# Routing and expert phases: where the fourth batch's second-choice rows are staged, when they are copied, and when expert 3's weights are loaded

A Trainium2 kernel in raw Bass, reviewed for correctness before it was run.

## The reference

~~~python
import numpy as np
import jax
import jax.numpy as jnp
def _softmax(x, axis=-1):
    return jax.nn.softmax(x, axis=axis)
def _gelu(x):
    return jax.nn.gelu(x, approximate=True)
def _silu(x):
    return jax.nn.silu(x)
def _sigmoid(x):
    return jax.nn.sigmoid(x)
def _layernorm(x, axis=-1, eps=1e-05):
    m = jnp.mean(x, axis=axis, keepdims=True)
    v = jnp.var(x, axis=axis, keepdims=True)
    return (x - m) / jnp.sqrt(v + eps)
def _scatter_add(tgt, idx, src, axis=0):
    return tgt.at[idx].add(src)
def _segment_sum(src, seg, n):
    return jax.ops.segment_sum(src, seg, n)
kernel_name = 'mk_seq_preln_d1_jaxref_r4_292138'
def setup_inputs(seed: int=0):
    np.random.seed(seed)
    _w = jnp.asarray
    def _L0_attn_setup():
        import jax, jax.numpy as jnp
        import numpy as np
        DIM = 256
        N_HEADS = 16
        HEAD_DIM = DIM // N_HEADS
        D_LATENT = 64
        B, T = (1, 1024)
        key = jax.random.key(seed)
        ks = jax.random.split(key, 6)
        s = 0.02
        return {'x': jax.random.normal(ks[0], (B, T, DIM), dtype=jnp.float32), 'W_DKV': jax.random.normal(ks[1], (DIM, D_LATENT), dtype=jnp.float32) * s, 'W_UK': jax.random.normal(ks[2], (D_LATENT, DIM), dtype=jnp.float32) * s, 'W_UV': jax.random.normal(ks[3], (D_LATENT, DIM), dtype=jnp.float32) * s, 'W_UQ': jax.random.normal(ks[4], (DIM, DIM), dtype=jnp.float32) * s, 'W_O': jax.random.normal(ks[5], (DIM, DIM), dtype=jnp.float32) * s}
    _L0_attn_in = _L0_attn_setup()
    def _L0_ffn_setup():
        import jax, jax.numpy as jnp
        import numpy as np
        D_MODEL = 256
        D_FF = 512
        NUM_EXPERTS = 8
        TOP_K = 2
        BATCH, SEQ = (2, 512)
        key = jax.random.key(seed)
        ks = jax.random.split(key, 5)
        s = 0.02
        x = jax.random.normal(ks[0], (BATCH, SEQ, D_MODEL), jnp.float32)
        Wr = jax.random.normal(ks[1], (D_MODEL, NUM_EXPERTS), jnp.float32) * s
        temp = jnp.ones((1,), jnp.float32)
        W1 = jax.random.normal(ks[2], (NUM_EXPERTS, D_MODEL, 2 * D_FF), jnp.float32) * s
        b1 = jnp.zeros((NUM_EXPERTS, 2 * D_FF), jnp.float32)
        W2 = jax.random.normal(ks[3], (NUM_EXPERTS, D_FF, D_MODEL), jnp.float32) * s
        b2 = jnp.zeros((NUM_EXPERTS, D_MODEL), jnp.float32)
        return {'x': x, 'Wr': Wr, 'temp': temp, 'W1': W1, 'b1': b1, 'W2': W2, 'b2': b2}
    _L0_ffn_in = _L0_ffn_setup()
    _d = {'L0_attn_x': _L0_attn_in['x'], 'L0_attn_W_DKV': _L0_attn_in['W_DKV'], 'L0_attn_W_UK': _L0_attn_in['W_UK'], 'L0_attn_W_UV': _L0_attn_in['W_UV'], 'L0_attn_W_UQ': _L0_attn_in['W_UQ'], 'L0_attn_W_O': _L0_attn_in['W_O'], 'L0_ffn_Wr': _L0_ffn_in['Wr'], 'L0_ffn_temp': _L0_ffn_in['temp'], 'L0_ffn_W1': _L0_ffn_in['W1'], 'L0_ffn_b1': _L0_ffn_in['b1'], 'L0_ffn_W2': _L0_ffn_in['W2'], 'L0_ffn_b2': _L0_ffn_in['b2']}
    _x0 = _d['L0_attn_x']
    _d['L0_attn_x'] = jax.random.normal(jax.random.fold_in(jax.random.key(seed), 1), (4, 1024, 256), dtype=_x0.dtype)
    del _x0
    return _d
def reference(L0_attn_x, L0_attn_W_DKV, L0_attn_W_UK, L0_attn_W_UV, L0_attn_W_UQ, L0_attn_W_O, L0_ffn_Wr, L0_ffn_temp, L0_ffn_W1, L0_ffn_b1, L0_ffn_W2, L0_ffn_b2):
    def _L0_attn_ref(x, W_DKV, W_UK, W_UV, W_UQ, W_O):
        import jax, jax.numpy as jnp
        import numpy as np
        DIM = 256
        N_HEADS = 16
        HEAD_DIM = DIM // N_HEADS
        D_LATENT = 64
        B, T = (1, 1024)
        b, t, d = x.shape
        h, hd = (N_HEADS, HEAD_DIM)
        c_kv = x @ W_DKV
        k = (c_kv @ W_UK).reshape(b, t, h, hd)
        v = (c_kv @ W_UV).reshape(b, t, h, hd)
        q = (x @ W_UQ).reshape(b, t, h, hd)
        scale = 1.0 / jnp.sqrt(jnp.asarray(hd, x.dtype))
        scores = jnp.einsum('bqhd,bkhd->bhqk', q, k) * scale
        causal = jnp.tril(jnp.ones((t, t), dtype=bool))
        scores = jnp.where(causal, scores, jnp.asarray(-jnp.inf, scores.dtype))
        probs = jax.nn.softmax(scores, axis=-1)
        ctx = jnp.einsum('bhqk,bkhd->bqhd', probs, v).reshape(b, t, d)
        return ctx @ W_O
    def _L0_ffn_ref(x, Wr, temp, W1, b1, W2, b2):
        import jax, jax.numpy as jnp
        import numpy as np
        D_MODEL = 256
        D_FF = 512
        NUM_EXPERTS = 8
        TOP_K = 2
        BATCH, SEQ = (2, 512)
        B, S, D = x.shape
        xf = x.reshape(-1, D)
        logits = xf @ Wr / temp
        topw, topi = jax.lax.top_k(logits, TOP_K)
        topw = jax.nn.softmax(topw, axis=-1)
        out = jnp.zeros_like(xf)
        for e in range(NUM_EXPERTS):
            h = xf @ W1[e] + b1[e]
            a, g = jnp.split(h, 2, axis=-1)
            y = a * jax.nn.silu(g) @ W2[e] + b2[e]
            we = jnp.sum(jnp.where(topi == e, topw, 0.0), axis=-1, keepdims=True)
            out = out + y * we
        return out.reshape(B, S, D)
    x = L0_attn_x
    x = x + _L0_attn_ref(_layernorm(x, axis=-1), L0_attn_W_DKV, L0_attn_W_UK, L0_attn_W_UV, L0_attn_W_UQ, L0_attn_W_O)
    x = x + _L0_ffn_ref(_layernorm(x, axis=-1), L0_ffn_Wr, L0_ffn_temp, L0_ffn_W1, L0_ffn_b1, L0_ffn_W2, L0_ffn_b2)
    return x
_drawn_inputs = setup_inputs
def setup_inputs(seed=0):
    import zlib
    import numpy as np
    out = dict(_drawn_inputs(seed))
    spreads = {'L0_ffn_b1': (0.0, 0.8), 'L0_ffn_b2': (0.0, 0.8)}
    factors = {'L0_attn_W_DKV': 8.0,
     'L0_attn_W_UK': 8.0,
     'L0_attn_W_UV': 8.0,
     'L0_attn_W_UQ': 8.0,
     'L0_attn_W_O': 8.0,
     'L0_ffn_W1': 3.029,
     'L0_ffn_W2': 3.007}
    for name, (base, spread) in spreads.items():
        noise = np.random.default_rng([zlib.crc32(name.encode()), seed]).standard_normal(out[name].shape)
        drawn = base * np.exp(spread * noise) if base else spread * noise
        out[name] = jnp.asarray(drawn.astype(out[name].dtype))
    for name, factor in factors.items():
        out[name] = (out[name] * factor).astype(out[name].dtype)
    return out
~~~

## The kernel before

This version passed the check below.

Parts that the change does not touch are left out, as marked.

~~~python
import math
from contextlib import ExitStack
import concourse.bass as bass
from concourse import mybir
F32 = mybir.dt.float32
F32R = mybir.dt.float32r
BF16 = mybir.dt.bfloat16
I32 = mybir.dt.int32
ALU = mybir.AluOpType
ACT = mybir.ActivationFunctionType
AX = mybir.AxisListType
P = 128
BATCH, SEQ, D = 4, 1024, 256
NTOK = BATCH * SEQ
DC = D // P
LAT = 64
HEADS, HD = 16, 16
QUAD = 4
NQUAD = BATCH * HEADS // QUAD
CHUNK = 512
NCHUNK = NTOK // CHUNK
TPC = CHUNK // P
QT = SEQ // P
EPS = 1e-5
SCALE = HD ** -0.5
EXPERTS, TOP, FF = 8, 2, 512
FC = FF // P
PARTS = 3
RUNS = [(0, 0, 3), (3 * HD, 0, 2), (5 * HD, 0, 1)]
STACK = 6 * HD
MAXROWS = STACK + PARTS
MASKED = -3.0e38
LOW, HIGH = 16512, 229344
BYTES = {F32: 4, F32R: 4, I32: 4, BF16: 2}
# ... lines 35 to 50 left out
def project_phase(nc, block, life, dram, stacks, room, x, w_dkv, w_uk, w_uv, w_uq):
    with ExitStack() as ctx:
        def sb(name, shape, dt=F32):
            return room(name, shape, dt)
        def ps(name, shape, dt=F32):
            return ctx.enter_context(nc.psum_tensor(name, shape, dt))
        def sem(name):
            return life.enter_context(nc.semaphore(name))
# ... lines 59 to 200 left out
        def _(act):
            def turned(n, c):
                act.wait_ge(xT_ps_ok, n + 1)
                nc.scalar.activation(xnT[c][:].rearrange("p c n -> p (c n)"), tv_ps[:], ACT.Copy).then_inc(xnT_ok, 1)
            def first(n, c, s):
                act.wait_ge(qk_ps_ok[s], n + 1)
                act.wait_ge(part_out[s][c], (rounds(n, c) + 1) * 16)
                nc.scalar.activation(part[s][c][:, :, (0, 2)[s], :], qk_ps[s][:], ACT.Copy).then_inc(part1_ok[s], 1)
            def second(n, c, s):
                act.wait_ge(rest_ok[s], n + 2)
                nc.scalar.activation(part[s][c][:, :, 1, :], rest[s][c][:], ACT.Copy).then_inc(part2_ok[s], 1)
            def leave_v(n, c):
                act.wait_ge(v_ps_ok, n + 1)
                act.wait_ge(v_st[c], (rounds(n, c) + 1) * 16)
                nc.scalar.activation(v_out[c][:].rearrange("p t d -> p (t d)"), tv_ps[:], ACT.Copy).then_inc(v_ok, 1)
            def step(n, c, left):
                first(n, c, 0)
# ... lines 218 to 316 left out
RING = 4
EARLY_STACKS = 2
STACKS_AT = 5
LOADS = 2 * len(RUNS)
HALF = 512
PER_HALF = HALF // P
UNITS = QT + PER_HALF
TOTAL = NQUAD * UNITS
PER_QUAD = UNITS * QUAD
PROB_BLOCKS = [(0, 0), (3, 0), (1, 0), (2, 0), (0, 1), (7, 1), (1, 1), (6, 1), (2, 1), (5, 1), (3, 1), (4, 1)]
MAX_BLOCKS = [(4, 0), (2, 0), (5, 0), (6, 1), (3, 0), (0, 0), (7, 1), (4, 1), (6, 0), (1, 0), (7, 0), (5, 1)]
HALF_DONE = [max(u for u, (_, half) in enumerate(PROB_BLOCKS) if half == h) + 1 for h in range(2)]
STACKS_BYTES = 2048 + 2 * 2048 + 2 * 4096 + 2 * RING * 8192 + 256
ATTENTION_BYTES = 42304
class Stacks:
    def __init__(self, nc, life, sb, dram):
# ... lines 333 to 342 left out
        self.const0 = life.enter_context(nc.semaphore("b_const0"))
        self.const_ok = life.enter_context(nc.semaphore("b_const_ok"))
        self.ones_ok = life.enter_context(nc.semaphore("b_ones_ok"))
        self.ok = [life.enter_context(nc.semaphore(f"b_stack_ok{w}")) for w in range(RING)]
        self.v_ok = [life.enter_context(nc.semaphore(f"b_v_in_ok{w}")) for w in range(2)]
# ... lines 348 to 360 left out
    EARLY_ONES, ONES = 2, 2 + RING
# ... lines 362 to 373 left out
W_RING = 4
W1_COLS = DC * 2 * FF
W_COLS = W1_COLS + FC * D
PIECE = 256
PIECES = W_COLS // PIECE
W_ORDER = (3, 4, 5, 6, 7, 2, 0, 1)
W_STAGES = 3
W_KEPT = EXPERTS - W_STAGES
W_LOAD_AT = (1, 2, 4, 6, 7, 9, 10, 12)
W_STORE_AT = (4, 6, 8, 9, 11)
SPLIT_FIRST, SPLIT_UNITS = UNITS, 20
class Weights:
    def __init__(self, nc, life, room, dram, w1, w2):
        self.nc, self.dram, self.w1, self.w2 = nc, dram, w1, w2
        self.ring = room("w_ring", [P, W_RING, 2, W_COLS], F32R)
        self.raw = room.beside("w_ring", "w_raw", [P, W_RING, 2, W_COLS])
        self.raw_ok = [life.enter_context(nc.semaphore(f"w_raw_ok{n}")) for n in range(W_STAGES)]
        self.stored = [life.enter_context(nc.semaphore(f"w_stored{n}")) for n in range(W_STAGES)]
        self.high_ok = life.enter_context(nc.semaphore("w_high_ok"))
        self.split_ok = life.enter_context(nc.semaphore("w_split_ok"))
        self.parts_in = [life.enter_context(nc.semaphore(f"w_parts_in{n}")) for n in range(2)]
    def load(self, sp, k):
        e, n = W_ORDER[k], k % W_STAGES
        if k >= W_STAGES:
            sp.wait_ge(self.stored[n], 32 * (k // W_STAGES))
        to = self.raw[:, n, 1, :]
        sp.dma_start(to[:, 0:W1_COLS].rearrange("p (c n) -> p c n", c=DC),
                     self.w1[e].rearrange("(c p) n -> p c n", p=P)).then_inc(self.raw_ok[n], 16)
        sp.dma_start(to[:, W1_COLS:W_COLS].rearrange("p (f n) -> p f n", f=FC),
                     self.w2[e].rearrange("(f p) n -> p f n", p=P)).then_inc(self.raw_ok[n], 16)
    def split(self, pool, k, piece):
        n, cols = k % W_STAGES, slice(piece * PIECE, (piece + 1) * PIECE)
        if piece == 0:
            pool.wait_ge(self.raw_ok[n], 32 * (k // W_STAGES + 1))
        self.nc.gpsimd.tensor_copy(self.ring[:, n, 0, cols], self.raw[:, n, 1, cols]).then_inc(self.high_ok, 1)
        pool.wait_ge(self.high_ok, k * PIECES + piece + 1)
        self.nc.gpsimd.tensor_tensor(self.ring[:, n, 1, cols], self.raw[:, n, 1, cols],
                                     self.ring[:, n, 0, cols].bitcast(F32), ALU.subtract).then_inc(self.split_ok, 1)
    def split_at(self, pool, unit):
# ... lines 413 to 416 left out
    def store(self, sp, k):
        n = k % W_STAGES
        sp.wait_ge(self.split_ok, (k + 1) * PIECES)
        for part in range(2):
            sp.dma_start(self.dram["w_parts"][W_ORDER[k] - W_STAGES, part],
                         self.ring[:, n, part, :].bitcast(F32)).then_inc(self.stored[n], 16)
    def load_parts(self, sp, e, layer):
        cols = (slice(0, W1_COLS), slice(W1_COLS, W_COLS))[layer]
        for part in range(2):
            sp.dma_start(self.ring[:, e % W_RING, part, cols].bitcast(F32),
                         self.dram["w_parts"][e - W_STAGES, part, :, cols]).then_inc(self.parts_in[layer], 16)
def prob_unit(u):
    j, half = PROB_BLOCKS[u]
# ... lines 430 to 439 left out
def attention_phase(nc, block, life, dram, stacks, projected, room, banks, route, weights):
    NM, NS = 4, 3
    NP = 16
    LEAD = UNITS + 4
    COMBINE_STEPS = 5
    TURN = 2
    LAG = 2
    HT = QUAD * QT
    DIAGONALS = QUAD * QT
# ... lines 449 to 460 left out
    def sem(name):
        return life.enter_context(nc.semaphore(name))
# ... lines 463 to 493 left out
    def _(sp):
# ... lines 495 to 505 left out
        for g in range(NQUAD + 2):
# ... lines 507 to 514 left out
            if g in W_STORE_AT:
                weights.store(sp, W_STORE_AT.index(g))
            if g in W_LOAD_AT:
                weights.load(sp, W_LOAD_AT.index(g))
            if g == NQUAD - 1:
                route.sync_first(sp)
# ... lines 521 to 533 left out
    def _(pool):
# ... lines 535 to 546 left out
        for unit in range(TOTAL):
            g, u = divmod(unit, UNITS)
            if u == PER_HALF and g + 1 < NQUAD:
                v_copy(g + 1)
            weights.split_at(pool, unit)
            if unit == ROOT_AT:
                route.inverse_root(pool)
# ... lines 554 to 606 left out
    def _(act):
        def acc_copy(g, half):
# ... lines 609 to 611 left out
            nc.scalar.activation(ctx_out[g % 2][:, half * HALF:(half + 1) * HALF], acc_ps[:],
                                 ACT.Copy).then_inc(acc_out[half], 1)
        def rows_copy(g):
            act.wait_ge(rows_ps_ok, g + 1)
            if g >= 2:
                act.wait_ge(rows_in[(g - 2) % RING], 16 * PARTS * ((g - 2) // RING + 1))
            nc.scalar.activation(max_rows[g % 2][:], turned_ps(g), ACT.Copy).then_inc(rows_ok, 1)
        for unit in range(-LEAD, TOTAL):
            if turned_at(unit + LEAD) is not None:
# ... lines 621 to 716 left out
BT = SEQ // P
REGION = NTOK + P
ROW_W, ROW_ID, ROW = D, D + 1, D + 2
SLOT_TILES = (TOP * NTOK + EXPERTS * (P - 1)) // P
ROW_BUFS = 6
SLOT_UNROLL = 2 * ROW_BUFS
SLOT_LEAD = 2 + (SLOT_TILES - 2) % SLOT_UNROLL
AHEAD = 3
TABLE = SLOT_TILES + AHEAD
AHEAD_OF = 1
SEGMENTS = EXPERTS + 1
MOST = NTOK // P
OUT_ROWS = NTOK + P
PAIRS = BT // 2
SCALES = DC * SEQ // CHUNK
BIG = 3.0e38
# ... lines 733 to 737 left out
NARROW = [(kind, b, t) for kind, b in (("project", 0), ("turn", 0), ("project", 1)) for t in range(PAIRS)]
INVERT_AT = (9 * UNITS + PER_HALF, 13 * UNITS + PER_HALF)
ROOT_AT = TOTAL - 12
POWER_AT = TOTAL - 6
SCATTER_AT = range(TOTAL - 6, TOTAL - 2)
class Route:
    def __init__(self, nc, life, early, freed, low, bias, banks, dram, x, w_o, w_r, temp, b_dram, weights, loaded,
                 second_row, out):
        def sem(name):
            return life.enter_context(nc.semaphore(name))
        def two(make, name, *rest):
            return [make(f"{name}{p}", *rest) for p in range(2)]
        self.nc, self.banks, self.dram, self.out = nc, banks, dram, out
        self.sources = x, w_o, w_r, temp, b_dram
        self.weights, self.bias, self.loaded = weights, bias, loaded
        self.xnT = [freed("c_xnT0", [P, 2, DC, P])]
        self.wo = freed("c_wo", [P, DC, D])
        self.xnT.append(freed("c_xnT1", [P, 2, DC, P]))
        self.heads = freed("c_heads", [P, DC, SEQ])
        self.last_heads = weights.raw[:, W_STAGES, 0, 0:DC * SEQ].rearrange("p (c n) -> p c n", c=DC)
        self.selectors = weights.raw[:, W_STAGES, 1, 0:BT * D].rearrange("p (t n) -> p t n", t=BT)
        self.x2 = [freed("c_x2_0", [P, BT, D])]
        self.scale = freed("c_scale", [P, DC, SEQ])
        self.x2.append(freed("c_x2_1", [P, BT, D]))
        self.same = freed.beside("c_heads", "r_same", [1, TABLE])
        self.row_of_tile = freed.beside("c_wo", "r_row_of_tile", [1, TABLE])
        self.passed = freed.beside("c_scale", "r_passed", [P, TABLE, SEGMENTS])
        self.first_row = [early("c_first_row0", [P, BT, ROW]), low("c_first_row1", [P, BT, ROW])]
        self.second_row = [low("c_second_row0", [P, BT, ROW]), second_row]
        self.pad_row = low("r_pad_row", [P, ROW])
        self.ident = early("m_ident", [P, P])
        self.tile_expert = early("m_tile_expert", [1, TABLE], I32)
        self.tile_row = early("m_tile_row", [1, TABLE], I32)
        self.fresh = early("m_fresh", [1, TABLE], I32)
        self.tiles_done = early("m_tiles_done", [1, SEGMENTS], I32)
        self.wr = early("c_wr", [P, DC, EXPERTS])
        self.temp_in = early("c_temp", [P, 1])
        self.inv_temp = early("c_inv_temp", [P, 1])
        self.den_in = two(early, "c_den_in", [P, P])
        self.inv_den = early("c_inv_den", [P, P])
        self.tile_level = early.beside("c_den_in1", "m_tile_level", [1, TABLE], I32)
        self.tile_f = early.beside("c_den_in0", "r_tile_f", [P, TABLE])
        self.jumped = self.fresh[:].bitcast(F32)
        self.stats = early("c_stats", [P, BT, 6])
        self.mean_var = early("c_mv", [P, BT, 2])
        self.var_eps = early("c_var_eps", [P, BT])
        self.inv_var = early("c_inv_var", [P, BT])
        self.root = early("c_root", [P, BT])
        self.newton = early("c_newton", [P, BT])
        self.rstd = early("c_rstd", [P, BT])
        self.shift = early("c_shift", [P, BT])
        self.minus_half = early("c_minus_half", [P, BT])
        tokens = [P, BT, EXPERTS]
        self.order = early("r_order", tokens)
        self.logits = early("r_logits", tokens)
        self.rank = early("r_rank", tokens)
        self.second = early("r_second", tokens)
# ... lines 795 to 848 left out
        self.xn_ok = sem("c_xn_ok")
        self.copy_ok = sem("c_copy_ok")
        self.xnT_ps_ok = sem("c_xnT_ps_ok")
        self.xnT_ok = sem("c_xnT_ok")
# ... lines 853 to 858 left out
        self.first_in_slot = two(sem, "r_first_in_slot")
        self.second_in_slot = sem("r_second_in_slot")
        self.second_ok = sem("r_second_ok")
        self.pad_row_ok = sem("r_pad_row_ok")
# ... lines 863 to 938 left out
    def sync(self, sp):
# ... lines 940 to 950 left out
        self.store_x2(sp, 3)
        sp.wait_ge(self.second_in_slot, 16 * BT * 2)
        for e in range(EXPERTS):
            for n in range(2):
# ... lines 955 to 962 left out
    def rows_written(self, eng, batches):
        for p in range(2):
            eng.wait_ge(self.first_in_slot[p], 16 * BT * ((batches + 1 - p) // 2))
        eng.wait_ge(self.second_in_slot, 16 * BT * batches)
    def pads_written(self, eng):
        eng.wait_ge(self.spare_st, 16 * (2 + EXPERTS))
# ... lines 969 to 997 left out
        pool.wait_ge(self.root_chain, 3)
        nc.gpsimd.tensor_tensor(newton[:], newton[:], var_eps[:], ALU.mult).then_inc(self.root_chain, 1)
        pool.wait_ge(self.root_chain, 4)
        nc.gpsimd.tensor_scalar(newton[:], newton[:], -0.5, 1.5, ALU.mult, ALU.add).then_inc(self.root_chain, 1)
        pool.wait_ge(self.root_chain, 5)
        nc.gpsimd.tensor_tensor(self.rstd[:], root[:], newton[:], ALU.mult).then_inc(self.rstd_ok, 1)
    def scatter(self, pool, b, k, row, done, these=range(BT)):
        pool.wait_ge(self.slot_ok, TOP * b + k + 1)
        for t in these:
            to = bass.IndirectOffsetOnAxis(ap=self.slot[b % 2][:, k, t:t + 1], axis=0)
            self.nc.gpsimd.indirect_dma_start(out=self.dram["rows"], out_offset=to, in_=row[:, t, :],
                                              in_offset=None).then_inc(done, 16)
    def first_scatter(self, pool, these):
        self.scatter(pool, 0, 0, self.first_row[0], self.first_in_slot[0], these)
    def gpsimd(self, pool):
        nc, pad_row = self.nc, self.pad_row
        pool.wait_ge(self.first_in_slot[0], 16 * BT)
        nc.gpsimd.tensor_copy(self.first_row[0][:, :, ROW_W], self.second_weight[0][:]).then_inc(self.second_ok, 1)
        pool.wait_ge(self.second_ok, 1)
        self.scatter(pool, 0, 1, self.first_row[0], self.second_in_slot)
        for p in range(2):
            pool.wait_ge(self.ctx_st[p], 32 * (NQUAD // 2))
        nc.gpsimd.memset(pad_row[:], 0.0).then_inc(self.zeroed, 1)
        pool.wait_ge(self.zeroed, 7)
        nc.gpsimd.iota(pad_row[:, ROW_ID:ROW].bitcast(I32), [[0, 1]], base=NTOK,
                       channel_multiplier=1).then_inc(self.pad_row_ok, 1)
        for b in range(1, BATCH):
            self.scatter(pool, b, 0, self.first_row[b % 2], self.first_in_slot[b % 2])
            second_row = self.second_row[b == 1]
            pool.wait_ge(self.second_in_slot, 16 * BT * b)
            nc.gpsimd.tensor_copy(second_row[:, :, ROW_W], self.second_weight[b % 2][:]).then_inc(self.second_ok, 1)
            nc.gpsimd.tensor_copy(second_row[:, :, ROW_ID].bitcast(I32), self.token_id[b % 2][:]).then_inc(
                self.second_ok, 1)
            pool.wait_ge(self.second_ok, 2 * b + 1)
            pool.wait_ge(self.copy_ok, b)
            self.scatter(pool, b, 1, second_row, self.second_in_slot)
    def invert(self, dve, b):
        dve.wait_ge(self.den_in_ok[b % 2], 16 * (b // 2 + 1))
        if b:
            dve.wait_ge(self.inv_den_st, 16 * b)
        self.nc.vector.reciprocal(self.inv_den[:], self.den_in[b % 2][:]).then_inc(self.inv_den_ok, 1)
    def vector(self, dve):
        nc = self.nc
        done = [0]
        top, one_hot, rank, key = self.top, self.one_hot, self.rank, self.key
        start, base, place, running = self.start, self.base, self.place, self.running
        def then(ins):
            done[0] += 1
            ins.then_inc(self.step, 1)
            dve.wait_ge(self.step, done[0])
        def wide(ap, n=EXPERTS):
            return ap.unsqueeze(2).to_broadcast([P, ap.shape[1], n])
        def scale_heads(b):
            dve.wait_ge(self.heads_in_ok, 16 * (b + 1))
            dve.wait_ge(self.scale_in_ok, 16 * DC * (b + 1))
            for k in range(SCALES):
                half = slice(k // DC * CHUNK, (k // DC + 1) * CHUNK)
# ... lines 1055 to 1098 left out
        def first_normalise():
            x2, row = self.x2[0], self.first_row[0]
            dve.wait_ge(self.rstd_ok, 1)
            for t in range(PAIRS + 1):
# ... lines 1103 to 1144 left out
        def slots(b):
            first_row, power, total, token_f = self.first_row[b % 2], self.power, self.total, self.token_f
            if b == 3:
                dve.wait_ge(self.second_in_slot, 16 * BT * 2)
            then(nc.vector.tensor_tensor(base[:], self.region[:], start[:], ALU.add))
            nc.vector.tensor_copy(first_row[:, :, ROW_ID].bitcast(I32), token_f[:])
            nc.vector.tensor_copy(self.token_id[b % 2][:], token_f[:])
            then(nc.vector.tensor_scalar(token_f[:], token_f[:], float(SEQ), None, ALU.add))
# ... lines 1153 to 1165 left out
            then(nc.vector.reciprocal(total[:], total[:]))
            nc.vector.tensor_copy(first_row[:, :, ROW_W], total[:])
            nc.vector.tensor_tensor(self.second_weight[b % 2][:], power[:], total[:], ALU.mult)
            for k in range(TOP):
# ... lines 1170 to 1242 left out
        first_normalise()
        scale_heads(1)
        choose(0)
        slots(0)
        residual(1)
        moments(1)
        scale_heads(2)
        shift(1)
        residual(2)
        moments(2)
        scale_last_heads()
        choose(1)
        slots(1)
        filled_by_two()
        shift(2)
        residual(3)
        moments(3)
        shift(3)
        choose(2)
        slots(2)
        full_tiles()
        choose(3)
        slots(3)
        pad_slots()
        tables()
    def exponent(self, act, b):
        act.wait_ge(self.gap_ok, b + 1)
        self.nc.scalar.activation(self.power[:], self.gap[:], ACT.Exp).then_inc(self.power_ok, 1)
    def last_copy(self, act):
        act.wait_ge(self.second_in_slot, 16 * BT * 3)
        self.nc.scalar.activation(self.second_row[0][:, :, 0:D], self.first_row[1][:, :, 0:D],
                                  ACT.Copy).then_inc(self.copy_ok, 1)
    def scalar(self, act):
        nc = self.nc
        def copy(b):
            nc.scalar.activation(self.second_row[b == 1][:, :, 0:D], self.first_row[b % 2][:, :, 0:D],
                                 ACT.Copy).then_inc(self.copy_ok, 1)
        def root(b):
            act.wait_ge(self.inv_var_ok, b)
            nc.scalar.activation(self.root[:], self.inv_var[:], ACT.Sqrt).then_inc(self.root_ok, 1)
        def normalise(b, evacuated):
            act.wait_ge(self.shift_ok, b)
            if b >= 2:
                act.wait_ge(self.first_in_slot[b % 2], 16 * BT * (b // 2))
                if b == 2:
                    act.wait_ge(self.second_in_slot, 16 * BT)
            for i in range(BT):
                last = nc.scalar.activation(self.first_row[b % 2][:, i, 0:D], self.x2[b % 2][:, i, :], ACT.Identity,
                                            bias=self.shift[:, i:i + 1], scale=self.rstd[:, i:i + 1])
                if i % 2:
                    last.then_inc(self.xn_ok, 1)
                    if i >= 3 and evacuated:
                        evacuate(b, i // 2 - 1)
            if evacuated:
                evacuate(b, PAIRS - 1)
        def evacuate(b, t):
            act.wait_ge(self.xnT_ps_ok, b * PAIRS + t + 1)
            nc.scalar.activation(self.xnT[t % 2][:].rearrange("p t c n -> p (t c n)"), self.turn_bank(b, t)[:],
                                 ACT.Copy).then_inc(self.xnT_ok, 1)
        act.wait_ge(self.pv_ok, TOTAL)
        root(1)
        normalise(1, True)
        self.exponent(act, 1)
        root(2)
        copy(1)
        normalise(2, True)
        root(3)
        normalise(3, False)
        self.exponent(act, 2)
        for t in range(PAIRS):
            evacuate(3, t)
        copy(2)
        self.exponent(act, 3)
    def narrow_bank(self, kind, b, t):
        return self.ring[NARROW.index((kind, b, t)) % len(self.ring)]
    def project_bank(self, b, t):
        return self.narrow_bank("project", b, t) if b < 2 else self.wide[t]
    def turn_bank(self, b, t):
        return self.turn_ps[t % 2] if b else self.narrow_bank("turn", 0, t)
    def narrow_free(self, pe, item):
        n = NARROW.index(item) - len(self.ring)
        if n >= 0:
            kind, b, t = NARROW[n]
            pe.wait_ge(self.x2_ok if kind == "project" else self.xnT_ok, b * PAIRS + t + 1)
    def project(self, pe, b, t):
        if b == 0 and t == 0:
            pe.wait_ge(self.small_in, 48)
        pe.wait_ge(self.heads_ok, b * SCALES + (2 * t * P // CHUNK + 1) * DC)
        if b < 2:
            self.narrow_free(pe, ("project", b, t))
        else:
            pe.wait_ge(self.x2_ok, (b - 1) * PAIRS + (t + 1 if b > 2 else PAIRS))
        for i in range(2):
            for c in range(DC):
                last = self.nc.tensor.matmul(self.project_bank(b, t)[:, i * D:(i + 1) * D],
                                             self.heads_of(b)[:, c, (2 * t + i) * P:(2 * t + i + 1) * P],
                                             self.wo[:, c, :], start=(c == 0), stop=(c == DC - 1))
        last.then_inc(self.proj_ok, 1)
    def turn(self, pe, b, t):
        pe.wait_ge(self.xn_ok, b * PAIRS + t + 1)
        if b == 0:
# ... lines 1344 to 1346 left out
        for i in range(2):
            for c in range(DC):
                last = self.nc.tensor.transpose(self.turn_bank(b, t)[:, (i * DC + c) * P:(i * DC + c + 1) * P],
                                                self.first_row[b % 2][:, 2 * t + i, c * P:(c + 1) * P],
                                                self.ident[:])
        last.then_inc(self.xnT_ps_ok, 1)
# ... lines 1353 to 1422 left out
def expert_phase(nc, block, life, route, weights, dram, room, banks, bias, loaded, out):
    def sb(name, shape, dt=F32):
        return room(name, shape, dt)
    def sem(name):
        return life.enter_context(nc.semaphore(name))
    ident, tile_expert, tile_row = route.ident, route.tile_expert, route.tile_row
    U, B = SLOT_UNROLL, ROW_BUFS
    LOOPS = (SLOT_TILES - SLOT_LEAD) // U
    rows = [sb(f"e_rows{n}", [P, ROW]) for n in range(B)]
    rowsT = [[sb(f"e_rowsT_{part}{n}", [P, D], F32R) for n in range(2)] for part in ("hi", "lo")]
    g_sum = [sb(f"e_g_sum{n}", [P, FF]) for n in range(2)]
# ... lines 1434 to 1462 left out
    w1_ready = sem("e_w1_ready")
    w2_ready = sem("e_w2_ready")
    def steps(eng, step):
        for n in range(SLOT_LEAD):
            step(n, n, n)
        with eng.Fori(0, LOOPS) as it:
            for t in range(SLOT_LEAD, SLOT_LEAD + U):
                step(it * U + t, t, None)
        for n in range(SLOT_TILES, SLOT_TILES + 3):
            step(n, n, n)
    def cycle(n, c, back=0, of=B):
        if isinstance(n, int):
            return (n - back) // of
        return (n - c) // of + (c - back) // of
    def entry(table, n):
        return table[0:1, n:n + 1] if isinstance(n, int) else table[0:1, bass.ds(n, 1)]
    @block.sync
    def _(sp):
        def done(e):
            n = e - W_RING + 1
            return sp.value_load(route.tiles_done[0:1, n:n + 1], min_val=0, max_val=SLOT_TILES)
        sp.sem_inc(landed, 1)
        sp.wait_ge(weights.split_ok, EXPERTS * PIECES)
        sp.sem_inc(w1_ready, W_STAGES)
        sp.sem_inc(w2_ready, W_STAGES)
        route.rows_written(sp, BATCH - 1)
        sp.sem_inc(landed, 1)
        route.store_pads(sp)
        for layer in range(2):
            weights.load_parts(sp, W_STAGES, layer)
        route.rows_written(sp, BATCH)
        route.pads_written(sp)
        sp.sem_inc(landed, 1)
        sp.wait_ge(weights.parts_in[0], 32)
        sp.sem_inc(w1_ready, 1)
        sp.wait_ge(weights.parts_in[1], 32)
        sp.sem_inc(w2_ready, 1)
        for e in range(W_RING, EXPERTS):
            sp.wait_ge(a_ok, done(e) + 1)
            weights.load_parts(sp, e, 0)
            if e == EXPERTS - 1:
                sp.wait_ge(y_ps_ok, done(W_RING) + 1)
                weights.load_parts(sp, W_RING, 1)
            sp.wait_ge(weights.parts_in[0], 32 * (e - W_RING + 2))
            sp.sem_inc(w1_ready, 1)
        for e in range(W_RING, EXPERTS):
            if e > W_RING:
                sp.wait_ge(y_ps_ok, done(e) + 1)
                weights.load_parts(sp, e, 1)
            sp.wait_ge(weights.parts_in[1], 32 * (e - W_RING + 2))
            sp.sem_inc(w2_ready, 1)
    @block.gpsimd
    def _(pool):
        def add(n, c):
            looped = not isinstance(n, int)
            if looped or n >= 3:
                fresh = pool.value_load(entry(route.fresh, n), min_val=0, max_val=16)
            pool.wait_ge(y_ok, n + 1 + B)
            pool.sem_inc(turn, 1)
            if looped or n >= 2:
                pool.wait_ge(added[c % 2], cycle(n, c, 0, 2) * 16)
                pool.sem_inc(turn, 1)
# ... lines 1525 to 1544 left out
    def _(dve):
# ... lines 1546 to 1552 left out
        def expert_of(n, c):
            if c not in kept:
                kept[c] = dve.value_load(entry(tile_expert, n), min_val=0, max_val=EXPERTS - 1)
            return kept[c]
        def bias_of(expert, layer, first, width):
            return bias[layer][:, bass.ds(expert, 1), first:first + width].rearrange("p e n -> p (e n)")
        def gated(n, c):
            expert = expert_of(n, c)
# ... lines 1561 to 1574 left out
        def biased(n, c):
            expert = expert_of(n, c)
            if not isinstance(n, int) or n >= B:
                dve.wait_ge(added[(c - B) % 2], (cycle(n, c, B, 2) + 1) * 16)
            nc.vector.tensor_copy(token[c % B][:], rows[c % B][:, ROW_ID:ROW].bitcast(I32))
            dve.wait_ge(y_ps_ok, n + 2)
            nc.vector.tensor_tensor(y[c % B][:], y_ps[c % 2], bias_of(expert, 1, 0, D),
# ... lines 1582 to 1597 left out
    def _(act):
# ... lines 1599 to 1604 left out
            row = act.value_load(entry(tile_row, n), min_val=0, max_val=EXPERTS * REGION)
            act.dma_start(rows[c % B][:], dram["rows"][bass.ds(row, P), :]).then_inc(rows_ok[c % B], 16)
        def rows_high(n, c):
            act.wait_ge(rowsT_ps_ok, n + 1)
            if not isinstance(n, int) or n >= 2:
                act.wait_ge(a_ok, n)
            nc.scalar.activation(rowsT[0][c % 2][:], rowsT_ps, ACT.Copy).then_inc(rowsT_hi_ok, 1)
        def silu(n, c):
            act.wait_ge(g_sum_ok, n + 1)
            nc.scalar.activation(gate[c % 2][:], g_sum[c % 2][:], ACT.Silu).then_inc(gate_ok, 1)
        def hidden_high(n, c):
            act.wait_ge(hiddenT_ps_ok, n + 1)
            if not isinstance(n, int) or n >= 2:
                act.wait_ge(y_ps_ok, n)
            nc.scalar.activation(hiddenT[0][c % 2][:], hiddenT_ps[:], ACT.Copy).then_inc(hiddenT_hi_ok, 1)
        def weighted(n, c):
            act.wait_ge(y_sum_ok, n + 1)
            nc.scalar.activation(y[c % B][:], y[c % B][:], ACT.Copy,
                                 scale=rows[c % B][:, ROW_W:ROW_W + 1]).then_inc(y_ok, 1)
        def step(n, c, value):
            if value is None or 2 <= n < SLOT_TILES + 2:
                hidden_high(n - 2, c - 2)
            if value is None or n + 1 < SLOT_TILES:
                rows_high(n + 1, c + 1)
            if value is None or 3 <= n < SLOT_TILES + 3:
                weighted(n - 3, c - 3)
            if value is None or n + AHEAD < TABLE:
                load(n + AHEAD, c + AHEAD)
            if c == 0:
                route.last_copy(act)
            if value is None or n < SLOT_TILES:
                silu(n, c)
        act.wait_ge(route.level_ok, 1)
        levels = [level_of(n) for n in range(AHEAD)]
        route.rows_written(act, BATCH - 2)
        route.tokens_written(act)
        act.wait_ge(route.tile_row_ok, 1)
        for n in range(AHEAD):
            load(n, n, levels[n])
            if n == 1:
                rows_high(0, 0)
        steps(act, step)
        for n in range(SLOT_TILES, TABLE):
            act.wait_ge(rows_ok[n % B], (n // B + 1) * 16)
    @block.tensor
    def _(pe):
        def rows_turned(n, c):
            pe.wait_ge(rows_ok[c % B], (cycle(n, c) + 1) * 16)
            if not isinstance(n, int) or n >= 1:
                pe.wait_ge(rowsT_ok, n)
            for d in range(DC):
                last = nc.tensor.transpose(rowsT_ps[:, d * P:(d + 1) * P], rows[c % B][:, d * P:(d + 1) * P],
                                           ident[:])
            last.then_inc(rowsT_ps_ok, 1)
        kept = {}
        def expert_of(n, c):
            if c not in kept:
                kept[c] = pe.value_load(entry(tile_expert, n), min_val=0, max_val=EXPERTS - 1)
            return kept[c]
        def moving(slot, part, first, width):
            return weights.ring[:, bass.ds(slot, 1), part, first:first + width].rearrange("p e n -> p (e n)")
        def up(n, c, last_known, turn_next):
            expert = expert_of(n, c)
# ... lines 1668 to 1722 left out
def build(nc, x, w_dkv, w_uk, w_uv, w_uq, w_o, w_r, temp, w1, b1, w2, b2, out):
    dram = {
        "q_parts": nc.dram_tensor("q_parts", [DC, PARTS, P, NTOK], BF16).ap(),
        "k_parts": nc.dram_tensor("k_parts", [DC, PARTS, P, NTOK], BF16).ap(),
        "v": nc.dram_tensor("v_rows", [NTOK, D], F32).ap(),
        "ctx": nc.dram_tensor("ctx_cols", [NQUAD, P, SEQ], F32).ap(),
        "den": nc.dram_tensor("ctx_dens", [BATCH * HEADS, SEQ], F32).ap(),
        "inv": nc.dram_tensor("ctx_invs", [BATCH * HEADS, SEQ], F32).ap(),
        "w_parts": nc.dram_tensor("w_parts", [W_KEPT, 2, P, W_COLS], F32).ap(),
        "rows": nc.dram_tensor("slot_rows", [EXPERTS * REGION + P, ROW], F32).ap(),
    }
    x = x.rearrange("b t d -> (b t) d")
    with ExitStack() as life:
        low = Room(nc, LOW, HIGH)
        weights = Weights(nc, life, low, dram, w1, w2)
        after = Room(nc, low.next, HIGH)
        attention = Room(nc, LOW + W_STAGES * 2 * W_COLS * BYTES[F32], HIGH)
        end = attention.next + ATTENTION_BYTES
        loaded = life.enter_context(nc.semaphore("loaded"))
# ... lines 1742 to 1746 left out
        bias = [over_stacks("m_b1", [P, EXPERTS, 2 * FF]), over_stacks("m_b2", [P, EXPERTS, D])]
        second_row = over_stacks.beside("m_b1", "c_second_row1", [P, BT, ROW])
        early = Room(nc, end, HIGH - STACKS_BYTES)
        projected = project_phase(nc, block, life, dram, stacks, Room(nc, LOW, end), x, w_dkv, w_uk, w_uv, w_uq)
        banks = [life.enter_context(nc.psum_tensor(f"bank{n}", [P, HALF], F32)) for n in range(8)]
        route = Route(nc, life, early, freed, after, bias, banks, dram, x, w_o, w_r, temp, (b1, b2), weights,
                      loaded, second_row, out)
        attention_phase(nc, block, life, dram, stacks, projected, attention, banks, route, weights)
        assert attention.next <= end and after.next <= end
        block.sync(route.sync)
# ... lines 1757 to 1760 left out
        room = Room(nc, upper.first["b_mask_max"], upper.first["b_v_aug0"])
        expert_phase(nc, block, life, route, weights, dram, room, banks, bias, loaded, out)
_INS = ["L0_attn_x", "L0_attn_W_DKV", "L0_attn_W_UK", "L0_attn_W_UV", "L0_attn_W_UQ", "L0_attn_W_O", "L0_ffn_Wr",
        "L0_ffn_temp", "L0_ffn_W1", "L0_ffn_b1", "L0_ffn_W2", "L0_ffn_b2"]
def kernel(**inputs):
# ... lines 1766 to 1770 left out
    for name in _INS:
        a = _np.ascontiguousarray(inputs[name])
        arrays[f"in_{name}"] = a
        args.append(nc.dram_tensor(f"in_{name}", a.shape, mybir.dt.from_np(a.dtype), kind="ExternalInput").ap())
    args.append(nc.dram_tensor("out_dram", (OUT_ROWS, D), F32, kind="ExternalOutput").ap())
# ... lines 1776 to 1779 left out
~~~

## The change

Batches 2 and 3 shared one staging buffer for the rows scattered to the second-choice expert. Batch 3's copy therefore had to wait for batch 2's scatter and sat inside the expert phase's first step. The change gives batch 3 its own buffer in the fourth slot of the weight ring, which is idle at that point, so ACT can copy batch 3 directly after batch 2 in the routing phase. Loading expert 3's weight parts into that slot moves behind the wait for all scatters.

~~~diff
--- before.py
+++ after.py
@@ -762,9 +762,10 @@
         self.same = freed.beside("c_heads", "r_same", [1, TABLE])
         self.row_of_tile = freed.beside("c_wo", "r_row_of_tile", [1, TABLE])
         self.passed = freed.beside("c_scale", "r_passed", [P, TABLE, SEGMENTS])
         self.first_row = [early("c_first_row0", [P, BT, ROW]), low("c_first_row1", [P, BT, ROW])]
-        self.second_row = [low("c_second_row0", [P, BT, ROW]), second_row]
+        third_row = weights.raw[:, W_STAGES, 1, 0:BT * ROW].rearrange("p (t n) -> p t n", t=BT)
+        self.second_row = [None, second_row, low("c_second_row0", [P, BT, ROW]), third_row]
         self.pad_row = low("r_pad_row", [P, ROW])
         self.ident = early("m_ident", [P, P])
         self.tile_expert = early("m_tile_expert", [1, TABLE], I32)
         self.tile_row = early("m_tile_row", [1, TABLE], I32)
@@ -1022,9 +1023,9 @@
         nc.gpsimd.iota(pad_row[:, ROW_ID:ROW].bitcast(I32), [[0, 1]], base=NTOK,
                        channel_multiplier=1).then_inc(self.pad_row_ok, 1)
         for b in range(1, BATCH):
             self.scatter(pool, b, 0, self.first_row[b % 2], self.first_in_slot[b % 2])
-            second_row = self.second_row[b == 1]
+            second_row = self.second_row[b]
             pool.wait_ge(self.second_in_slot, 16 * BT * b)
             nc.gpsimd.tensor_copy(second_row[:, :, ROW_W], self.second_weight[b % 2][:]).then_inc(self.second_ok, 1)
             nc.gpsimd.tensor_copy(second_row[:, :, ROW_ID].bitcast(I32), self.token_id[b % 2][:]).then_inc(
                 self.second_ok, 1)
@@ -1267,16 +1268,12 @@
         tables()
     def exponent(self, act, b):
         act.wait_ge(self.gap_ok, b + 1)
         self.nc.scalar.activation(self.power[:], self.gap[:], ACT.Exp).then_inc(self.power_ok, 1)
-    def last_copy(self, act):
-        act.wait_ge(self.second_in_slot, 16 * BT * 3)
-        self.nc.scalar.activation(self.second_row[0][:, :, 0:D], self.first_row[1][:, :, 0:D],
-                                  ACT.Copy).then_inc(self.copy_ok, 1)
     def scalar(self, act):
         nc = self.nc
         def copy(b):
-            nc.scalar.activation(self.second_row[b == 1][:, :, 0:D], self.first_row[b % 2][:, :, 0:D],
+            nc.scalar.activation(self.second_row[b][:, :, 0:D], self.first_row[b % 2][:, :, 0:D],
                                  ACT.Copy).then_inc(self.copy_ok, 1)
         def root(b):
             act.wait_ge(self.inv_var_ok, b)
             nc.scalar.activation(self.root[:], self.inv_var[:], ACT.Sqrt).then_inc(self.root_ok, 1)
@@ -1311,8 +1308,9 @@
         self.exponent(act, 2)
         for t in range(PAIRS):
             evacuate(3, t)
         copy(2)
+        copy(3)
         self.exponent(act, 3)
     def narrow_bank(self, kind, b, t):
         return self.ring[NARROW.index((kind, b, t)) % len(self.ring)]
     def project_bank(self, b, t):
@@ -1487,13 +1485,13 @@
         sp.sem_inc(w2_ready, W_STAGES)
         route.rows_written(sp, BATCH - 1)
         sp.sem_inc(landed, 1)
         route.store_pads(sp)
-        for layer in range(2):
-            weights.load_parts(sp, W_STAGES, layer)
         route.rows_written(sp, BATCH)
         route.pads_written(sp)
         sp.sem_inc(landed, 1)
+        for layer in range(2):
+            weights.load_parts(sp, W_STAGES, layer)
         sp.wait_ge(weights.parts_in[0], 32)
         sp.sem_inc(w1_ready, 1)
         sp.wait_ge(weights.parts_in[1], 32)
         sp.sem_inc(w2_ready, 1)
@@ -1629,10 +1627,8 @@
             if value is None or 3 <= n < SLOT_TILES + 3:
                 weighted(n - 3, c - 3)
             if value is None or n + AHEAD < TABLE:
                 load(n + AHEAD, c + AHEAD)
-            if c == 0:
-                route.last_copy(act)
             if value is None or n < SLOT_TILES:
                 silu(n, c)
         act.wait_ge(route.level_ok, 1)
         levels = [level_of(n) for n in range(AHEAD)]
~~~

## The check

The check is the build for the chip, then a run in the instruction-level simulator with its race detector on. The run must end, and the outputs must be finite and agree with the reference within bounds. The ways it can end:

A. it passes
B. a data race: two accesses to the same memory (SBUF, PSUM or DRAM) that nothing orders, a PSUM bank conflict among them
C. a semaphore race: a wait that different increments can meet, or an increment or clear that is not ordered with a wait and can change what the wait sees
D. deadlock or hang: instructions wait on each other for ever, whether the build finds the cycle, the simulator stops, or the run times out
E. NaN or inf turns up in an output or on the way
F. wrong values: finite, but they differ from the reference by more than the check allows
G. a read of memory that was never written or still holds another tile's data, or an access out of bounds
H. the build refuses the kernel: no space, an operand or instruction that the hardware rules do not allow, or a check of the builder such as low-precision accumulation
I. the chip stops the program with an error

## The review, before the run

**The new buffer's space.** `third_row` is `weights.raw[:, W_STAGES, 1, 0:BT * ROW]`. That is 8 × 258 = 2064 fp32 columns of `W_COLS` = 2048 + 1024 = 3072, so it fits in slot 3, part 1. The split stages use `k % W_STAGES`, slots 0 to 2 only. The view's partition step is one row of the tensor, and `row[:, t, :]` is 258 contiguous elements, a legal scatter source. The order of `low(...)` allocations is unchanged.

**Earlier users of these bytes: `selectors`.** `selectors` covers columns 0:2048 of the same part. Its reads are in omitted code; its shape suggests PE uses it to build the last batch's scale before `project(3)`. `copy(3)` follows `evacuate(3, 3)`, which waits `xnT_ps_ok` ≥ 16. That comes from PE's `turn(3, 3)`, which follows `project(3)` on PE and needs `xn_ok` from `normalise(3)`, after `residual(3)`. In the old version the load into this slot was already ordered behind `copy(2)`, the instruction directly before `copy(3)`.

**Earlier users: attention buffers.** The attention room starts at slot 3, so the 16 columns beyond `selectors` may alias an attention buffer.
- ACT has waited `pv_ok` ≥ `TOTAL`.
- `normalise(2)` waits `second_in_slot` ≥ 128, which puts ACT after Pool's attention program.
- `normalise(3)` waits `first_in_slot[1]` ≥ 128. Pool issues that scatter only after waiting for `ctx_st`, so the ctx stores have also landed.

**Later user: expert 3's weights.** `load_parts(sp, W_STAGES, layer)` writes both parts of slot 3. Left in its old place it would overwrite `third_row` in flight. It now follows `rows_written(sp, BATCH)`, which needs `second_in_slot` ≥ 16·8·4 = 512 and both `first_in_slot` ≥ 256. As the DMA page of the Trainium skill says, only the full count means all data has landed. Here it covers all eight second scatters of batch 3.

**Source of `copy(3)`.** `first_row[1][:, :, 0:D]` is written by `normalise(3)` on ACT. The trip `xn_ok` → PE → `xnT_ps_ok` → ACT orders the read. DVE's `slots(3)` also writes `ROW_ID` and `ROW_W` of the same tensor, and the `ROW_ID` write may now run concurrently, but those are columns 257 and 256, disjoint from 0:256. `copy(2)` against `slots(2)` had the same pattern and passed. Pool's writes of those columns in `third_row` are likewise disjoint from ACT's output.

**Reuse of the other buffers.** `second_row[2]` now serves only batch 2, so dropping the `16 * BT * 3` wait is sound. `second_row[0]` is `None`; the visible loops index 1 to 3 only. All 258 columns of `third_row` are written before the scatter: ACT under `copy_ok`, Pool under `second_ok`.

**Counts.** `copy_ok` gets one increment each from `copy(1)`, `copy(2)` and `copy(3)`, all on ACT; Pool waits 1, 2, 3. `second_ok` totals 7 and Pool waits `2 * b + 1`. Pool still waits `second_in_slot` ≥ 128·b before scatter `b`, so batches cannot mix in that count. `parts_in` keeps its 32 per layer.

**Removing the wait from ACT's expert steps.** Later ACT work no longer inherits the 384 count. Reuse of expert-room memory is likely covered by `y_ok`, which DVE raises after its routing, and by `tokens_written`. Row loads are gated by `rows_written(act, BATCH - 2)` and the `landed` level. `load(3)` already ran without the removed wait.

**Deadlock.** `copy(3)` adds no wait and releases Pool earlier. SP's waits before expert 3's load depend on routing and pad stores, not on expert work. The matching `w1_ready` and `w2_ready` increments were already behind these waits. The stores to `w_parts` were confirmed by `load` for k = 3 to 7.

**Numerics.** The same fp32 copy feeds the same scatter.

The least trusted place is the aliasing of slot 3, part 1, especially columns 2048:2064, because some users lie in omitted code. The visible chains order every known one.

Chances: A 0.87, B 0.06, C 0.01, D 0.02, E 0.005, F 0.015, G 0.01, H 0.005, I 0.005.

Forecast: A.

## The result

The version failed with a data race.

~~~text
RaceCondition: Single-core race (core 0)
READ(m_tiles_done_711) without proper synchronization with prior op WRITE(m_tiles_done_711) which is DVE instruction #1788, but this READ is only synchronized with DVE instructions through #1772.
Prior Instruction I-11716 : DVE TensorCopy wait:S[c_step]>=159 out=[dt.int32@m_tiles_done_711_set:[[9, 1], [1, 9]]] in=[dt.float32@r_tiles_end_764_set:[[9, 1], [1, 9]]] 
Current Instruction I-12182 :  SP TensorLoad out=[R[SP_tmp_load_m_tiles_done_711_12181]] in=[dt.int32@m_tiles_done_711_set+1:[[9, 1], [1, 1]]] 
~~~

## The repair

A later version passed the same check. Against the failing version:

~~~diff
--- before.py
+++ after.py
@@ -1485,18 +1485,19 @@
         sp.sem_inc(w2_ready, W_STAGES)
         route.rows_written(sp, BATCH - 1)
         sp.sem_inc(landed, 1)
         route.store_pads(sp)
         route.rows_written(sp, BATCH)
         route.pads_written(sp)
         sp.sem_inc(landed, 1)
         for layer in range(2):
             weights.load_parts(sp, W_STAGES, layer)
+        sp.wait_ge(route.tables_ok, 1)
         sp.wait_ge(weights.parts_in[0], 32)
         sp.sem_inc(w1_ready, 1)
         sp.wait_ge(weights.parts_in[1], 32)
         sp.sem_inc(w2_ready, 1)
         for e in range(W_RING, EXPERTS):
             sp.wait_ge(a_ok, done(e) + 1)
             weights.load_parts(sp, e, 0)
             if e == EXPERTS - 1:
                 sp.wait_ge(y_ps_ok, done(W_RING) + 1)
~~~

## Why

**The fault.** On SP, `done(e)` runs `sp.value_load(route.tiles_done[0:1, n:n + 1], ...)`. For the first trip, e = `W_RING` = 4, so n = 1. This is the `m_tiles_done_711_set+1` of the message. DVE writes the table with a TensorCopy from `r_tiles_end`, near the end of its routing program. No line of the expert phase's SP program waits for that write.

The wait in the same statement does not help. In `sp.wait_ge(a_ok, done(e) + 1)` the load supplies the wait's threshold, so it must run before the wait.

**What ordered it before.** The ordering was a side effect of where batch 3's copy stood. The old chain ran as follows:
- ACT waited `act.wait_ge(route.tile_row_ok, 1)`, loaded rows, and entered `step` with c == 0. There `rows_high(1, 1)` waited `rowsT_ps_ok` ≥ 2, and then `route.last_copy(act)` ran.
- `last_copy` made the third increment of `copy_ok`, after `copy(1)` and `copy(2)`.
- Pool's `pool.wait_ge(self.copy_ok, b)` with b = 3 needed that increment before batch 3's second scatter.
- SP's `route.rows_written(sp, BATCH)` waited `second_in_slot` ≥ 16·8·4 = 512, so it needed that scatter to land.

SP was therefore behind everything ACT had waited for up to `last_copy`. Since the old version passed the race detector, that must have included the write of this table.

**What the change did.** It deleted `last_copy` and put `copy(3)` after `copy(2)` in `Route.scalar`. ACT gets there without having waited `tile_row_ok`. The third `copy_ok` increment, the scatter and the count of 512 can now all come before `tables()` finishes. SP still has some order with DVE, through instruction #1772. The write is #1788, sixteen instructions later. The remaining SP waits, on `parts_in`, count DMA completions only and say nothing of DVE. That is the message.

Moving `load_parts(sp, W_STAGES, layer)` behind `rows_written(sp, BATCH)` is not the cause. It keeps the load off the new `third_row`, and it removed no wait in front of `done`. The new buffer itself is not named in the report.

**The repair.** Its one added line, `sp.wait_ge(route.tables_ok, 1)`, makes SP wait on DVE's table work directly. It stands before the first `done(W_RING)`, and so covers the loads of both loops. This is a real ordering and cures the fault. The later version passed the same check with the race detector on. Because the line follows the `load_parts` calls, the transfers of expert 3's weights are still issued without waiting for the tables.

**Not settled.** `tables()` and the line that increments `tables_ok` are left out. That the increment covers the write is inferred from the passing run. It is not shown which of ACT's expert-phase waits (`level_ok`, `tile_row_ok`, `y_ok`, or the PE work behind `rowsT_ps_ok`) carried the old ordering. It is also not shown which wait brings SP to #1772: the slots and the pad stores are both candidates.

## On a chip

It could do harm on a chip, because the architecture page of the Trainium skill says the engines run in parallel and synchronise only through semaphores. A stale `tiles_done` value could let SP pass `a_ok` or `y_ps_ok` too early and overwrite weights still in use, or hold it at too high a count. Whether SP would in fact overtake the sixteen DVE instructions up to the write, while it waits for scatters and weight loads, was not tried.

## The review in hindsight

The review missed the fault under "Removing the wait from ACT's expert steps". It asked only what the deleted wait gave to "Later ACT work". It did not ask what the deleted increment had given to others. The old third `copy_ok` increment came after `act.wait_ge(route.tile_row_ok, 1)`, and everything downstream of it inherited that.

The deadlock paragraph came within a step. It says `copy(3)` "releases Pool earlier" and that "SP's waits before expert 3's load depend on routing and pad stores, not on expert work". It took this as good news and did not read on to what SP loads next.

SP's expert program is printed whole, apart from the body of `store_pads`. `done` reads `route.tiles_done` with `value_load`, and between `rows_written(sp, BATCH)` and that load the only other waits are on pad stores and weight DMAs. Walking back from that load would have shown that, in the printed code, `last_copy` was the visible link to the tables; a wait inside the omitted `store_pads` could not be ruled out by reading.

The checks of the new buffer were not contradicted by the report, but they drew the distrust to slot 3 while the race lay in a table the diff never names.

## What to carry to other kernels

When a change moves a semaphore increment earlier on its engine, list every wait that engine had passed before the old place and not before the new one. Then follow the semaphore to each waiter, through other engines and DMA completions, and check what those engines read next that only the lost waits protected. A register load that computes a wait's threshold runs before that wait, so that wait cannot order it and something before the load must. Give such a table read a direct wait on its producer's semaphore, as the repair does, and check that the increment is attached to the write, to a later compute instruction or to an explicit drain of that engine, or comes behind a wait or an explicit drain that covers the write.
